# A change to a kernel

A Trainium2 kernel in raw Bass. Each change is traced through the code before it is run; then its result is given, and at the end why.

## The inputs

From the reference program:

~~~python
kernel_name = 'mk_seq_preln_d1_jaxref_r8_30298d'
_drawn_inputs = setup_inputs
def setup_inputs(seed: int=0):
    np.random.seed(seed)
    _w = jnp.asarray
    def _L0_attn_setup():
        import jax, jax.numpy as jnp
        import numpy as np
        D_MODEL = 128
        N_HEADS = 16
        D_HEAD = D_MODEL // N_HEADS
        B, L = (2, 256)
        key = jax.random.key(seed)
        ks = jax.random.split(key, 9)
        s = 1.0 / np.sqrt(D_MODEL)
        inp = {'x': jax.random.normal(ks[0], (B, L, D_MODEL), dtype=jnp.float32)}
        for i, name in enumerate(['wq', 'wk', 'wv', 'wo']):
            inp[name + '_w'] = jax.random.normal(ks[1 + 2 * i], (D_MODEL, D_MODEL), dtype=jnp.float32) * s
            inp[name + '_b'] = jax.random.normal(ks[2 + 2 * i], (D_MODEL,), dtype=jnp.float32) * 0.01
        return inp
    _L0_attn_in = _L0_attn_setup()
    def _L0_ffn_setup():
        import jax, jax.numpy as jnp
        import numpy as np
        NUM_EXPERTS = 8
        TOP_K = 2
        key = jax.random.key(seed)
        ks = jax.random.split(key, 6)
        B, S, D, H, E = (4, 128, 128, 256, NUM_EXPERTS)
        x = jax.random.normal(ks[0], (B, S, D), dtype=jnp.float32)
        Wg = jax.random.normal(ks[1], (D, E), dtype=jnp.float32) * 0.02
        W1 = jax.random.normal(ks[2], (E, D, H), dtype=jnp.float32) * 0.02
        b1 = jax.random.normal(ks[3], (E, H), dtype=jnp.float32) * 0.02
        W2 = jax.random.normal(ks[4], (E, H, D), dtype=jnp.float32) * 0.02
        b2 = jax.random.normal(ks[5], (E, D), dtype=jnp.float32) * 0.02
        return {'x': x, 'Wg': Wg, 'W1': W1, 'b1': b1, 'W2': W2, 'b2': b2}
    _L0_ffn_in = _L0_ffn_setup()
    _d = {'L0_attn_x': _L0_attn_in['x'], 'L0_attn_wq_w': _L0_attn_in['wq_w'], 'L0_attn_wq_b': _L0_attn_in['wq_b'], 'L0_attn_wk_w': _L0_attn_in['wk_w'], 'L0_attn_wk_b': _L0_attn_in['wk_b'], 'L0_attn_wv_w': _L0_attn_in['wv_w'], 'L0_attn_wv_b': _L0_attn_in['wv_b'], 'L0_attn_wo_w': _L0_attn_in['wo_w'], 'L0_attn_wo_b': _L0_attn_in['wo_b'], 'L0_ffn_Wg': _L0_ffn_in['Wg'], 'L0_ffn_W1': _L0_ffn_in['W1'], 'L0_ffn_b1': _L0_ffn_in['b1'], 'L0_ffn_W2': _L0_ffn_in['W2'], 'L0_ffn_b2': _L0_ffn_in['b2']}
    _x0 = _d['L0_attn_x']
    _d['L0_attn_x'] = jax.random.normal(jax.random.fold_in(jax.random.key(seed), 1), (8, 512, 128), dtype=_x0.dtype)
    del _x0
    return _d
def setup_inputs(seed=0):
    import zlib
    import numpy as np
    out = dict(_drawn_inputs(seed))
    spreads = {}
    factors = {'L0_attn_wq_b': 5.877,
     'L0_attn_wk_b': 8.0,
     'L0_attn_wv_b': 8.0,
     'L0_attn_wo_b': 200.0,
     'L0_ffn_Wg': 21.42,
     'L0_ffn_W1': 24.238,
     'L0_ffn_b1': 178.831,
     'L0_ffn_W2': 8.0,
     'L0_ffn_b2': 200.0}
    for name, (base, spread) in spreads.items():
        noise = np.random.default_rng([zlib.crc32(name.encode()), seed]).standard_normal(out[name].shape)
        drawn = base * np.exp(spread * noise) if base else spread * noise
        out[name] = jnp.asarray(drawn.astype(out[name].dtype))
    for name, factor in factors.items():
        out[name] = (out[name] * factor).astype(out[name].dtype)
    return out
~~~

## The kernel

This version passes the check below. Parts that the changes do not touch are left out, as marked.

~~~python
from contextlib import ExitStack
import concourse.bass as bass
from concourse import mybir
ALU = mybir.AluOpType
ACT = mybir.ActivationFunctionType
AX_X = mybir.AxisListType.X
F32 = mybir.dt.float32
BF16 = mybir.dt.bfloat16
I32 = mybir.dt.int32
U32 = mybir.dt.uint32
P = 128
HEADS = 16
DH = P // HEADS
EPS = 1e-5
def wait(eng, sem, value, most=None):
    if isinstance(value, int):
        value = value if most is None else min(value, most)
        if value <= 0:
            return
    eng.wait_ge(sem, value)
def tile_slots(stages, n_tiles):
    lags = [lag for lag, _ in stages]
    for s in range(min(lags), n_tiles + max(lags)):
# ... lines 24 to 30 stand in the diff
    N = B * T
    TOKENS = N * P
# ... lines 33 to 46 stand in the diff
    EARLY = READ
    LATE = BLOCKS - EARLY
    EARLY_AFTER = 3
    FINAL_AT = 4
    assert EARLY <= G and EARLY * P + E * (P - 1) <= SEEN * T * P * K
    RING = 4
    OUTER_RING = 3
    QKV_RING = 2 * T
    AHEAD = [range(0, T), range(T, 2 * T), range(2 * T, N)]
    assert D == P and T == 4 and H == HC * P
    with ExitStack() as ctx:
        def sb(name, shape, dt=F32):
            return ctx.enter_context(nc.sbuf_tensor(name, shape, dt))
        def sem(name):
            return ctx.enter_context(nc.semaphore(name))
        dispatched = nc.dram_tensor("dispatched", [PAD_BLOCK + P, ROW], F32, kind="Internal").ap()
        returned = nc.dram_tensor("returned", [K * TOKENS, D], F32, kind="Internal").ap()
# ... lines 64 to 67 left out
        ident = sb("ident", [P, P])
        causal = sb("causal", [P, P])
        earlier = sb("earlier", [P, P], BF16)
        ones = sb("ones", [P, P], BF16)
        headmask = sb("headmask", [P, P])
        expert_no = sb("expert_no", [P, E])
        region_of = sb("region_of", [1, E])
        region_h = sb("region_h", [P, E], BF16)
# ... lines 76 to 88 stand in the diff
        w2_sb = sb("w2_sb", [P, HC, E * D])
        b2_rows = sb("b2_rows", [P, E * D])
# ... lines 91 to 95 left out
        x_sb = sb("x_sb", [P, N * D])
        eps = sb("eps", [P, 1])
# ... lines 98 to 103 stand in the diff
        back = sb("back", [P, N * K * D])
        xn = sb("xn", [P, RING, D])
        xnT = sb("xnT", [P, RING, P])
        qT = sb("qT", [P, T, P])
        qkv = sb("qkv", [P, QKV_RING, 3 * D])
# ... lines 109 to 111 left out
        o_sb = sb("o_sb", [P, RING, D])
        oT = sb("oT", [P, RING, P])
        stats2 = sb("stats2", [P, N, 6])
# ... lines 115 to 128 stand in the diff
        slot = sb("slot", [P, N * K], I32)
        seen_i = sb("seen_i", [1, E], I32)
# ... lines 131 to 148 left out
        xt = sb("xt", [P, G, ROW])
        xT = sb("xT", [P, W, P])
        w1_of = sb("w1_of", [P, W, H])
        hT = sb("hT", [P, W, HC, P])
# ... lines 153 to 170 stand in the diff
        passed, fills, ident_done, masks_done, ids_done, consts = (
            sem("passed"), sem("fills"), sem("ident_done"), sem("masks_done"), sem("ids_done"), sem("consts"))
        x_in = [sem(f"x_in{b}") for b in range(B)]
        w_qkv_in, w_o_in, w_g_in, w_ffn = sem("w_qkv_in"), sem("w_o_in"), sem("w_g_in"), sem("w_ffn")
        bias_in, bias_step, bias_done = sem("bias_in"), sem("bias_step"), sem("bias_done")
        eps_done, first_done = sem("eps_done"), sem("first_done")
        stats_raw, stats_done, log1_done, rstd_done, norm_done = sem("stats_raw"), sem("stats_done"), sem("log1_done"), sem("rstd_done"), sem("norm_done")
        xn_done, T1_done, xnT_done = sem("xn_done"), sem("T1_done"), sem("xnT_done")
        qkv_mm, qkv_done, qT_mm, qT_done = sem("qkv_mm"), sem("qkv_done"), sem("qT_mm"), sem("qT_done")
        outer_done, run_done, kv_done, state_done = sem("outer_done"), sem("run_done"), sem("kv_done"), sem("state_done")
        prod_done, o_done, oT_mm, oT_done = sem("prod_done"), sem("o_done"), sem("oT_mm"), sem("oT_done")
# ... lines 182 to 190 stand in the diff
        first_dispatch_done, seen_mm, seen_done, early_step, early_done, table_zero = (
            sem("first_dispatch_done"), sem("seen_mm"), sem("seen_done"), sem("early_step"), sem("early_done"), sem("table_zero"))
        cnt_mm, table_step, end_row_done, table_done, pads_done = sem("cnt_mm"), sem("table_step"), sem("end_row_done"), sem("table_done"), sem("pads_done")
        xt_in = [sem(f"xt_in{t}") for t in range(G)]
        TX_done, xT_done, w1_done, h_mm, hT_done, y_mm, y_done = (
            sem("TX_done"), sem("xT_done"), sem("w1_done"), sem("h_mm"), sem("hT_done"), sem("y_mm"), sem("y_done"))
        return_done = [sem(f"return_done{t}") for t in range(G)]
        back_in = [sem(f"back_in{b}") for b in range(B)]
        first_added, both_added = sem("first_added"), sem("both_added")
        stored = sem("stored")
        b2_in, b2_step, b2_done = sem("b2_in"), sem("b2_step"), sem("b2_done")
        def tile(g):
            return x_sb[:, g * P:(g + 1) * P]
        def states(g):
            return (T - 1) * (g // T) + g % T if g >= 0 else 0
        def returns(t):
# ... lines 207 to 212 stand in the diff
            return ap.partition_broadcast(P)
        x_t = x.rearrange("b (t p) d -> b p t d", p=P)
        out_t = out.rearrange("b (t p) d -> b p t d", p=P)
        back_t = returned.rearrange("(b t p k) d -> b p t (k d)", b=B, t=T, k=K)
# ... lines 217 to 225 left out
        @block.sync
        def _(sp):
# ... lines 228 to 239 stand in the diff
                sp.dma_start(w2_sb[:, c, :].rearrange("p (e d) -> p e d", e=E),
                             w2[:, c * P:(c + 1) * P, :].rearrange("e p d -> p e d")).then_inc(w_ffn, 16)
            sp.wait_ge(b2_step, 1)
            for part in range(3):
                sp.dma_start(b2_rows[32 * part:32 * part + 1, :], b2.rearrange("(one n) -> one n", one=1)).then_inc(b2_in, 16)
            sp.wait_ge(consts, N_CONSTS)
            sp.wait_ge(fills, N_FILLS)
            sp.dma_start(dispatched[PAD_BLOCK:PAD_BLOCK + P, :], padding[:, :]).then_inc(pads_done, 16)
            sp.wait_ge(b2_step, 6)
            for part, piece in enumerate((b2_high, b2_middle, b2_low)):
                sp.dma_start(b2_parts[32 * part:32 * part + 1, :], piece[32 * part:32 * part + 1, :]).then_inc(b2_done, 16)
            row_of = {}
            def load_block(n):
                if n % READ == 0:
                    row_of.update(enumerate(read(mybir.EngineType.SP, row_at[0:1, n:min(n + READ, BLOCKS)], PAD_BLOCK), n))
                wait(sp, return_done[n % G], 16 * (n // G))
                sp.dma_start(xt[:, n % G, :], dispatched[bass.ds(row_of[n], P), :]).then_inc(xt_in[n % G], 16)
            sp.wait_ge(early_done, 4)
            sp.wait_ge(first_dispatch_done, 16 * SEEN * T * K)
# ... lines 259 to 275 left out
        def _(pool):
# ... lines 277 to 298 left out
            def outer_product(g):
# ... lines 300 to 312 left out
            def split_bias(g):
# ... lines 314 to 316 left out
                if g == 9:
                    pool.wait_ge(b2_step, 3)
                    pool.tensor_tensor(b2_rest[:, :], b2_rows[:, :], b2_high[:, :], ALU.subtract).then_inc(b2_step, 1)
# ... lines 320 to 322 left out
                if g == 11:
                    pool.wait_ge(b2_step, 5)
                    pool.tensor_tensor(b2_low[:, :], b2_rest[:, :], b2_middle[:, :], ALU.subtract).then_inc(b2_step, 1)
# ... lines 326 to 338 stand in the diff
                pool.indirect_dma_start(
                    out=returned[:, :], out_offset=bass.IndirectOffsetOnAxis(ap=xt[:, n % G, D:D + 1].bitcast(I32), axis=0),
                    in_=y_sb[:, n % G, :], in_offset=None,
                    bounds_check=K * TOKENS - 1, oob_is_err=False).then_inc(return_done[n % G], 16)
            tile_slots([(0, send_back)], BLOCKS)
        @block.scalar
        def _(act):
# ... lines 346 to 352 stand in the diff
            def deviation1(n):
                own = AHEAD[n]
                act.wait_ge(stats_done, own.stop)
# ... lines 356 to 370 stand in the diff
                act.activation(xn[:, g % RING, :], tile(g), ACT.Identity, bias=norm[:, g, 1:2],
                               scale=norm[:, g, 0:1]).then_inc(xn_done, 1)
            def xnT_out(g):
                wait(act, T1_done, g + 1)
                wait(act, qkv_mm, g + 1 - RING)
                act.activation(xnT[:, g % RING, :], ps_T1, ACT.Identity).then_inc(xnT_done, 1)
            def qkv_out(g):
                old = g - QKV_RING
                wait(act, qkv_mm, g + 1)
# ... lines 380 to 393 stand in the diff
                act.activation(rows[:, g, :, 0:D], tile(g).unsqueeze(1).to_broadcast([P, K, D]), ACT.Identity,
                               bias=norm2[:, g, 1:2], scale=norm2[:, g, 0:1]).then_inc(rows_done, 1)
            def qT_out(g):
                if g % T == 0:
                    return
                wait(act, qT_mm, states(g))
                wait(act, oT_mm, g + 1 - T)
                act.activation(qT[:, g % T, :], ps_qT, ACT.Identity).then_inc(qT_done, 1)
            def oT_out(g):
# ... lines 403 to 415 stand in the diff
            def bias_registers(n):
                if n == EARLY:
# ... lines 418 to 420 left out
            def xT_out(n):
                wait(act, TX_done, n + 1)
                wait(act, h_mm, n + 1 - W)
                act.activation(xT[:, n % W, :], ps_x[n % 2], ACT.Identity).then_inc(xT_done, 1)
# ... lines 425 to 430 left out
            tile_slots([(1, xT_out), (3, hT_out), (-3, bias_registers)], BLOCKS)
# ... lines 432 to 435 left out
        def _(dve):
# ... lines 437 to 451 left out
            def mean1_out(b):
                own = range(b * T, (b + 1) * T)
                dve.wait_ge(x_in[b], 16)
                for g in own:
                    dve.bn_stats(stats[:, g, :], tile(g)).then_inc(stats_raw, 1)
                for g in own:
                    dve.wait_ge(stats_raw, g + 1)
                    dve.bn_aggr(mv[:, g, :], stats[:, g, :]).then_inc(stats_done, 1)
            def scale1_out(n):
                own = AHEAD[n]
                dve.wait_ge(rstd_done, n + 1)
                dve.scalar_tensor_tensor(out=norm[:, own.start:own.stop, 1], in0=mv[:, own.start:own.stop, 0], scalar=-1.0,
                                         in1=norm[:, own.start:own.stop, 0], op0=ALU.mult, op1=ALU.mult).then_inc(norm_done, 1)
            def scales_ahead(g):
                if g == 2:
# ... lines 467 to 473 stand in the diff
                dve.bn_stats(stats2[:, g, :], tile(g)).then_inc(stats2_raw, 1)
# ... lines 475 to 483 stand in the diff
                wait(dve, o_done, g - 1)
                q = heads(qkv[:, g % QKV_RING, 0:D]).unsqueeze(2).to_broadcast([P, HEADS, DH, DH])
                run = ps_run[g % 2].rearrange("p u f -> p (u f)").rearrange("p (h b a) -> p h b a", h=HEADS, b=DH)
                dve.tensor_tensor(prod[:, g % 2, :].rearrange("p (h b a) -> p h b a", h=HEADS, b=DH), run, q,
                                  ALU.mult).then_inc(prod_done, 1)
            def state_out(g):
                if g % T == 0:
                    return
                wait(dve, kv_done, states(g))
                wait(dve, oT_mm, g + 1 - T)
                dve.tensor_tensor(state[:, g % T, :], ps_state, headmask[:, :], ALU.mult).then_inc(state_done, 1)
            def attend_sum(g):
                wait(dve, prod_done, g + 1)
                wait(dve, oT_mm, g + 1 - RING)
                dve.tensor_reduce(o_sb[:, g % RING, :], prod[:, g % 2, :].rearrange("p (f a) -> p f a", a=DH),
                                  AX_X, ALU.add).then_inc(o_done, 1)
            def over_e(ap):
                return ap[:, :].unsqueeze(2).to_broadcast([P, T, E])
# ... lines 502 to 516 stand in the diff
                for u in range(T):
                    wait(dve, top_done, T * b + u + 1)
# ... lines 519 to 538 stand in the diff
                wait(dve, picked_done, b + 1)
                wait(dve, before_done, b + 1)
                with nc.allow_low_precision("whole numbers up to 64 are exact in bfloat16"):
                    dve.tensor_reduce(picked[:, b + 1, T, :], picked[:, b, :, :].rearrange("p t e -> p e t"),
                                      AX_X, ALU.add).then_inc(before_done, 1)
            def places(g):
# ... lines 545 to 548 left out
                if b == SEEN:
                    dve.wait_ge(seen_mm, 1)
                    dve.tensor_copy(seen_i[:, :], ps_seen).then_inc(seen_done, 1)
                dve.tensor_tensor(place_of[:, :, :, :], pick[:, :, :, :], ps_place.unsqueeze(2).to_broadcast([P, T, K, E]),
                                  ALU.mult).then_inc(placeof_done, 1)
                wait(dve, placeof_done, b + 1)
# ... lines 555 to 560 stand in the diff
                dve.wait_ge(consts, N_CONSTS)
                dve.wait_ge(seen_done, 1)
# ... lines 563 to 567 left out
                dve.tensor_tensor_scan(end_full[:, :], one_row[:, :], n_full[:, :], 0.0, ALU.mult, ALU.add).then_inc(early_step, 1)
# ... lines 569 to 571 left out
                dve.tensor_tensor(past[:, 0:EARLY, :], block_no[:, 0:EARLY].unsqueeze(2).to_broadcast([1, EARLY, E]),
                                  end_early[:, 1:E + 1].unsqueeze(1).to_broadcast([1, EARLY, E]), ALU.is_ge).then_inc(early_step, 1)
                dve.tensor_tensor(n_early[:, 0:E], end_early[:, 1:E + 1], end_early[:, 0:E], ALU.subtract).then_inc(early_step, 1)
                dve.wait_ge(early_step, 6)
                dve.tensor_scalar(early_jump[:, :], n_early[:, 0:E], -float(P), float(REGION), ALU.mult, ALU.add).then_inc(early_step, 1)
                dve.tensor_scalar(first_row[:, :], n_early[:, 0:1], float(P), None, ALU.mult).then_inc(early_step, 1)
                dve.tensor_reduce(expert_f[:, 0:EARLY], past[:, 0:EARLY, :], AX_X, ALU.add).then_inc(early_step, 1)
# ... lines 579 to 589 left out
            def final_table(n):
# ... lines 591 to 600 left out
                dve.tensor_tensor(n_rest[:, :], n_blocks[:, :], n_early[:, 0:E], ALU.subtract).then_inc(table_step, 1)
                dve.tensor_tensor(n_moved[:, :], n_blocks[:, :], n_early[:, 1:E + 1], ALU.subtract).then_inc(table_step, 1)
                dve.wait_ge(table_step, 5)
                dve.tensor_tensor_scan(end_block[:, :], one_row[:, :], n_rest[:, :], 0.0, ALU.mult, ALU.add).then_inc(table_step, 1)
                dve.tensor_scalar(jump[:, :], n_moved[:, :], -float(P), float(REGION), ALU.mult, ALU.add).then_inc(table_step, 1)
                dve.wait_ge(table_step, 7)
                dve.tensor_tensor(past[:, EARLY:BLOCKS, :], block_no[:, 0:LATE].unsqueeze(2).to_broadcast([1, LATE, E]),
                                  end_block[:, :].unsqueeze(1).to_broadcast([1, LATE, E]), ALU.is_ge).then_inc(table_step, 1)
                dve.wait_ge(table_step, 8)
                dve.tensor_reduce(expert_f[:, EARLY:BLOCKS], past[:, EARLY:BLOCKS, :], AX_X, ALU.add).then_inc(table_step, 1)
                dve.wait_ge(table_step, 9)
                dve.tensor_tensor(skipped[:, EARLY:BLOCKS, :], past[:, EARLY:BLOCKS, :],
                                  jump[:, :].unsqueeze(1).to_broadcast([1, LATE, E]), ALU.mult).then_inc(table_step, 1)
                experts_out(EARLY, BLOCKS, table_done)
                dve.wait_ge(table_step, 10)
                dve.tensor_reduce(row_f[:, EARLY:BLOCKS], skipped[:, EARLY:BLOCKS, :], AX_X, ALU.add).then_inc(table_step, 1)
                dve.wait_ge(table_step, 11)
                dve.tensor_tensor(row_f[:, EARLY:BLOCKS], row_f[:, EARLY:BLOCKS], block_row[:, 0:LATE], ALU.add).then_inc(table_step, 1)
# ... lines 619 to 624 stand in the diff
            dve.tensor_copy(bias_high[:, :], bias_bc[:, :]).then_inc(bias_step, 1)
            dve.wait_ge(bias_step, 3)
            dve.tensor_tensor(bias_rest[:, :], bias_bc[:, :], bias_high[:, :], ALU.subtract).then_inc(bias_step, 1)
            dve.tensor_copy(bias_parts[0:1, :], bias_high[0:1, :]).then_inc(bias_done, 1)
            dve.wait_ge(bias_step, 4)
            dve.tensor_copy(bias_middle[:, :], bias_rest[:, :]).then_inc(bias_step, 1)
            dve.wait_ge(bias_step, 5)
            dve.tensor_copy(bias_parts[32:33, :], bias_middle[32:33, :]).then_inc(bias_done, 1)
            dve.tensor_tensor(bias_parts[64:65, :], bias_rest[64:65, :], bias_middle[64:65, :], ALU.subtract).then_inc(bias_done, 1)
            mean1_out(1)
            scale1_out(1)
            for b in range(2, B):
# ... lines 637 to 646 stand in the diff
            def registers(n):
                if n == EARLY:
# ... lines 649 to 653 left out
                wait(dve, h_mm, n + 1 - W)
                dve.tensor_copy(w1_of[:, n % W, :], w1_sb[:, bass.ds(w1_from[n], H)]).then_inc(w1_done, 1)
# ... lines 656 to 662 stand in the diff
                y_b = back[:, b * T * K * D:(b + 1) * T * K * D].rearrange("p (t k d) -> p t k d", t=T, k=K)
                dve.wait_ge(back_in[b], 16)
                dve.tensor_tensor(x2_b, x2_b, y_b[:, :, 0, :], ALU.add).then_inc(first_added, 1)
                dve.wait_ge(first_added, b + 1)
                dve.tensor_tensor(x2_b, x2_b, y_b[:, :, 1, :], ALU.add).then_inc(both_added, 1)
        @block.tensor
        def _(pe):
# ... lines 670 to 698 stand in the diff
                          start=(u % T == 0), stop=True, skip_group_check=True).then_inc(kv_done, 1)
            def running_sums(g):
# ... lines 701 to 706 left out
                                   start=True, stop=True)
                mm.then_inc(run_done, 1)
# ... lines 709 to 716 stand in the diff
                    mm = pe.matmul(ps_oT, state[:, g % T, :], qT[:, g % T, :], start=False, stop=True)
                mm.then_inc(oT_mm, 1)
# ... lines 719 to 740 stand in the diff
                b = g // T
                if b == 0:
# ... lines 743 to 749 stand in the diff
                    pe.matmul(ps_place[:, u + 1:T, :], ones[:, :],
                              picked[:, b, u, :].unsqueeze(1).to_broadcast([P, T - 1 - u, E]),
                              start=False, stop=False, skip_group_check=True)
                pe.matmul(ps_place, ones[:, :], picked[:, b, T, :].unsqueeze(1).to_broadcast([P, T, E]),
                          start=False, stop=False, skip_group_check=True)
                pe.matmul(ps_place, ones[:, :], region_h[:, :].unsqueeze(1).to_broadcast([P, T, E]),
                          start=False, stop=True, skip_group_check=True).then_inc(place_mm, 1)
                if b == SEEN:
# ... lines 758 to 765 stand in the diff
            pe.wait_ge(early_done, 4)
            pe.wait_ge(w_ffn, (2 + HC) * 16)
            w2_from = {}
            def registers(n):
# ... lines 770 to 773 left out
            def transpose_x(n):
                pe.wait_ge(xt_in[n % G], 16 * (n // G + 1))
                wait(pe, xT_done, n - 1)
                pe.transpose(ps_x[n % 2], xt[:, n % G, 0:D], ident[:, :]).then_inc(TX_done, 1)
# ... lines 778 to 785 left out
            def output(n):
                wait(pe, hT_done, HC * (n + 1))
                wait(pe, y_done, n - 1)
                for c in range(HC):
                    pe.matmul(ps_y[n % 2], hT[:, n % W, c, :], w2_sb[:, c, bass.ds(w2_from[n], D)], start=(c == 0), stop=False)
                wait(pe, b2_done, 3 * 16)
                pe.matmul(ps_y[n % 2], ones[:, :], b2_parts[:, bass.ds(w2_from[n], D)], start=False, stop=True).then_inc(y_mm, 1)
            tile_slots([(2, hidden), (0, transpose_x), (4, output), (-3, registers)], BLOCKS)
_OUT = (8, 512, 128)
def kernel(L0_attn_x, L0_attn_wq_w, L0_attn_wq_b, L0_attn_wk_w, L0_attn_wk_b, L0_attn_wv_w, L0_attn_wv_b,
           L0_attn_wo_w, L0_attn_wo_b, L0_ffn_Wg, L0_ffn_W1, L0_ffn_b1, L0_ffn_W2, L0_ffn_b2):
    import numpy as np
    import concourse.bacc as bacc
    from concourse.bass_utils import run_bass_kernel_spmd
    arrays = {
        "x": L0_attn_x,
# ... lines 802 to 807 stand in the diff
        "b1": np.asarray(L0_ffn_b1).reshape(-1, 128).T,
        "w2": L0_ffn_W2,
        "b2": np.asarray(L0_ffn_b2).reshape(-1),
    }
    arrays = {name: np.ascontiguousarray(a) for name, a in arrays.items()}
# ... lines 813 to 816 left out
    preln_linear_attention_moe(nc, out=out, **args)
    result = run_bass_kernel_spmd(nc, [arrays], core_ids=[0])
    return result.results[0]["out"]
~~~

## The check

Each version is built for the chip and then run in the instruction-level simulator with its race detector on. The run must end, and the outputs must be finite and agree with the reference within bounds. A version can fail by a data race, a semaphore race, a deadlock, NaN or inf, wrong values, a read of memory that it has not written, or a refusal by the build. The simulator fills memory that was never written with NaN and refuses most reads of bytes that still belong to an earlier tile. The race detector takes semaphore waits and drains, with what follows from them, as order. Queue order serves between TensorE's matmuls and transposes, except in the row-tile case below; on another engine it does not order a compute instruction's write after an earlier compute instruction's read, whatever the distance. It also counts as data races, when nothing orders them, two engines on one PSUM bank and 32-partition quadrant, reads included; two matmuls from different row tiles of one tiling mode into one bank and quadrant; and two Pool instructions in which different Q7 cores both read or both write the same 16 partitions, the cores being counted from each operand's start partition. A wait on an engine's compute instruction covers its earlier compute instructions. Most reads of SBUF or PSUM bytes last written under another tensor's name are refused, padding included.

## Change 1, to the kernel above

~~~diff
--- before.py
+++ after.py
@@ -24,7 +24,7 @@
         for lag, stage in stages:
             if 0 <= s - lag < n_tiles:
                 stage(s - lag)
-def preln_linear_attention_moe(nc, x, w_qkv, b_qkv, w_o, b_o, w_gate, w1, b1, w2, b2, out):
+def preln_linear_attention_moe(nc, x, w_qkv, b_qkv, w_o, w_o_rows, b_o, w_gate, w1, b1, w2, b2, out):
     B, L, D = x.shape
     E, _, H = w1.shape
     T = L // P
@@ -33,14 +33,16 @@
     HC = H // P
     OUTER = D * DH
     K = 2
-    ROW = D + 2
+    ROW = D + 3
+    PROJ = 3 * D + E
+    ATT = E + D
+    BIAS = PROJ + ATT
     REGION = TOKENS + P
     PAD_BLOCK = E * REGION
     NOWHERE = K * TOKENS
     G = 16
     W = 4
     READ = 16
-    STATE_AFTER = 7
     BLOCKS = (K * TOKENS + E * (P - 1)) // P
     TABLE = -(-BLOCKS // READ) * READ
     SEEN = 3
@@ -76,13 +78,19 @@
         block_no = sb("block_no", [1, BLOCKS])
         block_row = sb("block_row", [1, BLOCKS])
         padding = sb("padding", [P, ROW])
-        wqkv_sb = sb("wqkv_sb", [P, 3 * D])
-        bias_bc = sb("bias_bc", [P, 4 * D])
-        bias_high = sb("bias_high", [P, 4 * D], BF16)
-        bias_rest = sb("bias_rest", [P, 4 * D])
-        bias_middle = sb("bias_middle", [P, 4 * D], BF16)
-        bias_parts = sb("bias_parts", [P, 4 * D], BF16)
-        wo_sb = sb("wo_sb", [P, D])
+        wqkv_sb = sb("wqkv_sb", [P, PROJ])
+        center = sb("center", [P, P])
+        w_o_rows_sb = sb("w_o_rows_sb", [P, D])
+        b_o_col = sb("b_o_col", [P, 1])
+        bias_bc = sb("bias_bc", [P, BIAS])
+        bias_high = sb("bias_high", [P, BIAS], BF16)
+        bias_rest = sb("bias_rest", [P, BIAS])
+        bias_middle = sb("bias_middle", [P, BIAS], BF16)
+        bias_parts = sb("bias_parts", [P, BIAS], BF16)
+        wo_sb = sb("wo_sb", [P, ATT])
+        gate_b_high = sb("gate_b_high", [P, E], BF16)
+        gate_b_rest = sb("gate_b_rest", [P, E])
+        gate_b_middle = sb("gate_b_middle", [P, E], BF16)
         wg_sb = sb("wg_sb", [P, E])
         w1_sb = sb("w1_sb", [P, E * H])
         b1_col = sb("b1_col", [P, E * HC])
@@ -98,6 +106,9 @@
         first_log = sb("first_log", [P, 1])
         log1 = sb("log1", [P, N])
         log2 = sb("log2", [P, N])
+        std1 = sb("std1", [P, N])
+        negmean = sb("negmean", [P, N])
+        gx = sb("gx", [P, N, E])
         stats = sb("stats", [P, N, 6])
         mv = sb("mv", [P, N, 2])
         norm = sb("norm", [P, N, 2])
@@ -115,14 +126,13 @@
         mv2 = sb("mv2", [P, N, 2])
         norm2 = sb("norm2", [P, N, 2])
         rows = sb("rows", [P, N, K, ROW])
-        xn2T = sb("xn2T", [P, RING, P])
         gmax = sb("gmax", [P, T])
         shifted = sb("shifted", [P, T, E])
         expd = sb("expd", [P, T, E])
         gsum = sb("gsum", [P, T])
-        grec = sb("grec", [P, T])
         top = sb("top", [P, T, E])
         top_i = sb("top_i", [P, T, E], U32)
+        top_f = sb("top_f", [P, T, K])
         pick = sb("pick", [P, T, K, E])
         picked = sb("picked", [P, B + 1, T + 1, E], BF16)
         place_of = sb("place_of", [P, T, K, E])
@@ -153,18 +163,18 @@
         y_sb = sb("y_sb", [P, G, D])
         ps = ctx.enter_context(nc.psum_tensor("ps", [P, 8, 512], F32))
         ps_run = [ps[:, 2:4, :], ps[:, 4:6, :]]
-        ps_qkv = ps[:, 0, 0:3 * D]
-        ps_lg = ps[:, 0, 3 * D:3 * D + T * E].rearrange("p (t e) -> p t e", t=T)
+        ps_lg = ps[:, 0, 0:T * E].rearrange("p (t e) -> p t e", t=T)
+        ps_place = ps[:, 0, T * E + D:2 * T * E + D].rearrange("p (t e) -> p t e", t=T)
+        ps_cnt = ps[0:1, 0, 2 * T * E + D:2 * T * E + D + E]
+        ps_seen = ps[0:1, 0, 2 * T * E + D + E:2 * T * E + D + 2 * E]
+        ps_gate = ps[:, 0, 0:E]
+        ps_gate_o = ps[:, 0, E:2 * E]
+        ps_gate_b = ps[:, 0, 2 * E:3 * E]
         ps_state = ps[:, 1, 0:D]
-        ps_expert = ps[:, 1, D:D + E]
         ps_T1 = ps[:, 6, 0:P]
         ps_qT = ps[:, 6, P:2 * P]
         ps_oT = ps[:, 6, 2 * P:3 * P]
-        ps_T2 = ps[:, 6, 3 * P:4 * P]
-        ps_att = ps[:, 7, 0:P]
-        ps_place = ps[:, 7, P:P + T * E].rearrange("p (t e) -> p t e", t=T)
-        ps_cnt = ps[0:1, 7, P + T * E:P + T * E + E]
-        ps_seen = ps[0:1, 7, P + T * E + E:P + T * E + 2 * E]
+        ps_qkv = ps[:, 7, 0:PROJ]
         ps_x = [ps[:, u, 0:P] for u in range(2)]
         ps_h = [ps[:, 2 + u, 0:H] for u in range(2)]
         ps_y = [ps[:, 4 + u, 0:D] for u in range(2)]
@@ -182,9 +192,12 @@
         att_mm, x2_done = sem("att_mm"), sem("x2_done")
         stats2_raw, stats2_done, log2_done, rstd2_done, norm2_done = (
             sem("stats2_raw"), sem("stats2_done"), sem("log2_done"), sem("rstd2_done"), sem("norm2_done"))
-        rows_done, T2_done, xn2T_done, lg_mm = sem("rows_done"), sem("T2_done"), sem("xn2T_done"), sem("lg_mm")
+        rows_done, gx_done, std1_done, negmean_done = sem("rows_done"), sem("gx_done"), sem("std1_done"), sem("negmean_done")
+        center_done, gate_mm, gate_done, gate_o_mm, gate_o_done, gate_b_step, gate_b_done = (
+            sem("center_done"), sem("gate_mm"), sem("gate_done"), sem("gate_o_mm"), sem("gate_o_done"), sem("gate_b_step"), sem("gate_b_done"))
+        logits_done, topf_done = sem("logits_done"), sem("topf_done")
         gmax_done, shift_done, exp_done, gsum_done = sem("gmax_done"), sem("shift_done"), sem("exp_done"), sem("gsum_done")
-        expert_done, grec_done, top_done, topi_done = sem("expert_done"), sem("grec_done"), sem("top_done"), sem("topi_done")
+        top_done, topi_done = sem("top_done"), sem("topi_done")
         chosen_done, pick_done, picked_done, before_done, place_mm = (
             sem("chosen_done"), sem("pick_done"), sem("picked_done"), sem("before_done"), sem("place_mm"))
         placeof_done, slot_done, dispatch_done = sem("placeof_done"), sem("slot_done"), sem("dispatch_done")
@@ -207,6 +220,9 @@
             return (BLOCKS - t - 1) // G + 1
         def batches(g):
             return (g + 1) // T if g >= 0 else 0
+        def ps_out(g):
+            at = g % T * E
+            return ps[:, 0, at:at + ATT]
         def heads(ap):
             return ap.rearrange("p (h a) -> p h a", h=HEADS)
         def bcast(ap):
@@ -228,12 +244,14 @@
             def load_x(b):
                 return sp.dma_start(x_sb[:, b * T * D:(b + 1) * T * D].rearrange("p (t d) -> p t d", t=T), x_t[b])
             load_x(0).then_inc(x_in[0], 16)
-            sp.dma_start(wqkv_sb[:, :], w_qkv).then_inc(w_qkv_in, 16)
+            sp.dma_start(wg_sb[:, :], w_gate).then_inc(w_g_in, 16)
+            sp.dma_start(wqkv_sb[:, 0:3 * D], w_qkv).then_inc(w_qkv_in, 16)
             load_x(1).then_inc(x_in[1], 16)
-            sp.dma_start(wo_sb[:, :], w_o).then_inc(w_o_in, 16)
+            sp.dma_start(wo_sb[:, E:ATT], w_o).then_inc(w_o_in, 16)
+            sp.dma_start(w_o_rows_sb[:, :], w_o_rows).then_inc(w_o_in, 16)
+            sp.dma_start(b_o_col[:, :], b_o.rearrange("(d one) -> d one", one=1)).then_inc(w_o_in, 16)
             for b in range(2, B):
                 load_x(b).then_inc(x_in[b], 16)
-            sp.dma_start(wg_sb[:, :], w_gate).then_inc(w_g_in, 16)
             sp.dma_start(w1_sb[:, :].rearrange("d (e h) -> d e h", e=E), w1.rearrange("e d h -> d e h")).then_inc(w_ffn, 16)
             sp.dma_start(b1_col[:, :], b1).then_inc(w_ffn, 16)
             for c in range(HC):
@@ -326,13 +344,13 @@
             def dispatch(g):
                 wait(pool, slot_done, batches(g - g % T + T - 1))
                 wait(pool, rows_done, g + 1)
-                wait(pool, chosen_done, g + 1)
+                wait(pool, chosen_done, 2 * batches(g - g % T + T - 1))
                 apart(pool)
                 for k in range(K):
                     pool.indirect_dma_start(
                         out=dispatched[:, :], out_offset=bass.IndirectOffsetOnAxis(ap=slot[:, g * K + k:g * K + k + 1], axis=0),
                         in_=rows[:, g, k, :], in_offset=None).then_inc(first_dispatch_done if g < SEEN * T else dispatch_done, 16)
-            tile_slots([(16, dispatch), (0, outer_product), (0, split_bias)], N)
+            tile_slots([(10, dispatch), (0, outer_product), (0, split_bias)], N)
             def send_back(n):
                 wait(pool, y_done, n + 1)
                 apart(pool)
@@ -346,7 +364,7 @@
             act.wait_ge(bias_step, 1)
             for part in range(3):
                 act.dma_start(bias_bc[32 * part:32 * part + 1, 0:3 * D], b_qkv.rearrange("(one n) -> one n", one=1)).then_inc(bias_in, 16)
-                act.dma_start(bias_bc[32 * part:32 * part + 1, 3 * D:4 * D], b_o.rearrange("(one n) -> one n", one=1)).then_inc(bias_in, 16)
+                act.dma_start(bias_bc[32 * part:32 * part + 1, PROJ + E:BIAS], b_o.rearrange("(one n) -> one n", one=1)).then_inc(bias_in, 16)
             act.wait_ge(eps_done, 1)
             act.preload_act_table_set("natural_log_exp_and_others")
             act.activation(first_log[:, :], eps[:, :], ACT.Ln).then_inc(first_done, 1)
@@ -356,15 +374,27 @@
                 act.activation(log1[:, own.start:own.stop], mv[:, own.start:own.stop, 1], ACT.Ln, bias=eps[:, 0:1]).then_inc(log1_done, 1)
                 act.wait_ge(log1_done, n + 1)
                 act.activation(norm[:, own.start:own.stop, 0], log1[:, own.start:own.stop], ACT.Exp, scale=-0.5).then_inc(rstd_done, 1)
+                act.activation(std1[:, own.start:own.stop], log1[:, own.start:own.stop], ACT.Exp, scale=0.5).then_inc(std1_done, 1)
             def deviations_ahead(g):
                 if g == 0 or g == 3:
                     deviation1(1 if g == 0 else 2)
+            def gate_weights_out(g):
+                if g == 0:
+                    act.wait_ge(gate_o_mm, 1)
+                    act.activation(wo_sb[:, 0:E], ps_gate_o, ACT.Identity).then_inc(gate_o_done, 1)
             def variance_log2(g):
                 wait(act, stats2_done, g + 1)
                 act.activation(log2[:, g:g + 1], mv2[:, g, 1:2], ACT.Ln, bias=eps[:, 0:1]).then_inc(log2_done, 1)
             def scale2_out(g):
                 wait(act, log2_done, g + 1)
                 act.activation(norm2[:, g, 0:1], log2[:, g:g + 1], ACT.Exp, scale=-0.5).then_inc(rstd2_done, 1)
+            def negative_mean2(g):
+                wait(act, stats2_done, g + 1)
+                act.activation(negmean[:, g:g + 1], mv2[:, g, 0:1], ACT.Identity, scale=-1.0).then_inc(negmean_done, 1)
+            def shift2_out(g):
+                wait(act, rstd2_done, g + 1)
+                wait(act, negmean_done, g + 1)
+                act.activation(norm2[:, g, 1:2], norm2[:, g, 0:1], ACT.Identity, scale=negmean[:, g:g + 1]).then_inc(norm2_done, 1)
             def normalize(g):
                 wait(act, norm_done, 1 + (g >= AHEAD[1].start) + (g >= AHEAD[2].start))
                 wait(act, T1_done, g + 1 - RING)
@@ -380,14 +410,18 @@
                 wait(act, outer_done, old + 1)
                 wait(act, prod_done, old + 1)
                 wait(act, kv_done, states(old - old % T + T - 1))
-                act.activation(qkv[:, g % QKV_RING, :], ps_qkv, ACT.Identity).then_inc(qkv_done, 1)
+                act.activation(qkv[:, g % QKV_RING, :], ps_qkv[:, 0:3 * D], ACT.Identity).then_inc(qkv_done, 1)
+                wait(act, std1_done, 1 + (g >= AHEAD[1].start) + (g >= AHEAD[2].start))
+                act.activation(gx[:, g, :], ps_qkv[:, 3 * D:PROJ], ACT.Identity, scale=std1[:, g:g + 1]).then_inc(gx_done, 1)
             def exponentials(g):
                 if g % T < T - 1:
                     return
                 wait(act, shift_done, batches(g))
+                wait(act, rstd2_done, g + 1)
                 wait(act, topi_done, g + 1 - T)
                 wait(act, gsum_done, batches(g) - 1)
-                act.activation(expd[:, :, :], shifted[:, :, :], ACT.Exp).then_inc(exp_done, 1)
+                for u in range(T):
+                    act.activation(expd[:, u, :], shifted[:, u, :], ACT.Exp, scale=norm2[:, g + 1 - T + u, 0:1]).then_inc(exp_done, 1)
             def rows_out(g):
                 wait(act, norm2_done, g + 1)
                 wait(act, x2_done, g + 1)
@@ -403,13 +437,11 @@
                 wait(act, oT_mm, g + 1)
                 wait(act, att_mm, g + 1 - RING)
                 act.activation(oT[:, g % RING, :], ps_oT, ACT.Identity).then_inc(oT_done, 1)
-            def xn2T_out(g):
-                wait(act, T2_done, g + 1)
-                wait(act, lg_mm, g + 1 - RING)
-                act.activation(xn2T[:, g % RING, :], ps_T2, ACT.Identity).then_inc(xn2T_done, 1)
             deviation1(0)
-            tile_slots([(10, variance_log2), (12, exponentials), (10, scale2_out), (2, qkv_out), (11, xn2T_out), (1, xnT_out), (6, qT_out), (10, rows_out),
-                        (0, normalize), (7, oT_out), (0, deviations_ahead)], N)
+            act.wait_ge(gate_mm, 1)
+            act.activation(wqkv_sb[:, 3 * D:PROJ], ps_gate, ACT.Identity).then_inc(gate_done, 1)
+            tile_slots([(7, shift2_out), (2, qkv_out), (5, oT_out), (1, xnT_out), (0, normalize), (2, gate_weights_out), (6, variance_log2), (6, scale2_out),
+                        (6, exponentials), (4, qT_out), (7, rows_out), (6, negative_mean2), (0, deviations_ahead)], N)
             act.wait_ge(early_done, 4)
             act.wait_ge(w_ffn, (2 + HC) * 16)
             bias_at = {}
@@ -467,7 +499,7 @@
                     scale1_out(2)
             def add_residual(g):
                 wait(dve, att_mm, g + 1)
-                dve.tensor_tensor(tile(g), ps_att, tile(g), ALU.add).then_inc(x2_done, 1)
+                dve.tensor_tensor(tile(g), ps_out(g)[:, E:ATT], tile(g), ALU.add).then_inc(x2_done, 1)
             def stats2_out(g):
                 wait(dve, x2_done, g + 1)
                 apart(dve)
@@ -475,9 +507,6 @@
             def mean2_out(g):
                 wait(dve, stats2_raw, g + 1)
                 dve.bn_aggr(mv2[:, g, :], stats2[:, g, :]).then_inc(stats2_done, 1)
-            def shift2_out(g):
-                wait(dve, rstd2_done, g + 1)
-                dve.tensor_scalar(norm2[:, g, 1:2], mv2[:, g, 0:1], -1.0, norm2[:, g, 0:1], ALU.mult, ALU.mult).then_inc(norm2_done, 1)
             def attend(g):
                 wait(dve, run_done, g + 1)
                 wait(dve, qkv_done, g + 1)
@@ -502,15 +531,19 @@
             def softmax_start(g):
                 if g % T < T - 1:
                     return
-                wait(dve, lg_mm, g + 1)
+                b = g // T
+                wait(dve, att_mm, g + 1)
+                wait(dve, gx_done, g + 1)
+                dve.tensor_tensor(ps_lg, ps_lg, gx[:, b * T:(b + 1) * T, :], ALU.add).then_inc(logits_done, 1)
+                wait(dve, logits_done, b + 1)
                 dve.tensor_reduce(gmax[:, :], ps_lg, AX_X, ALU.max).then_inc(gmax_done, 1)
-                wait(dve, gmax_done, batches(g))
+                wait(dve, gmax_done, b + 1)
                 dve.tensor_tensor(shifted[:, :, :], ps_lg, over_e(gmax), ALU.subtract).then_inc(shift_done, 1)
             def softmax_end(g):
                 if g % T < T - 1:
                     return
                 b = g // T
-                wait(dve, exp_done, b + 1)
+                wait(dve, exp_done, T * (b + 1))
                 for u in range(T):
                     dve.max(top[:, u, :], expd[:, u, :]).then_inc(top_done, 1)
                 dve.tensor_reduce(gsum[:, :], expd[:, :, :], AX_X, ALU.add).then_inc(gsum_done, 1)
@@ -519,20 +552,16 @@
                     apart(dve)
                     dve.max_index(top_i[:, u, :], top[:, u, :], expd[:, u, :]).then_inc(topi_done, 1)
                 wait(dve, topi_done, g + 1)
-                wait(dve, expert_done, 1)
-                if g + STATE_AFTER < N:
-                    wait(dve, kv_done, states(g + STATE_AFTER))
-                dve.tensor_tensor(pick[:, :, :, :], top_i[:, :, 0:K].unsqueeze(3).to_broadcast([P, T, K, E]),
-                                  ps_expert.unsqueeze(1).unsqueeze(1).to_broadcast([P, T, K, E]),
-                                  ALU.is_equal).then_inc(pick_done, 1)
+                dve.tensor_copy(top_f[:, :, :], top_i[:, :, 0:K]).then_inc(topf_done, 1)
+                wait(dve, ids_done, 1)
+                dve.tensor_copy(rows[:, g + 1 - T:g + 1, :, D + 1], top[:, :, 0:K]).then_inc(chosen_done, 1)
                 wait(dve, gsum_done, b + 1)
-                dve.reciprocal(grec[:, :], gsum[:, :]).then_inc(grec_done, 1)
-                wait(dve, grec_done, b + 1)
-                wait(dve, ids_done, 1)
+                dve.reciprocal(rows[:, g + 1 - T:g + 1, :, D + 2], gsum[:, :].unsqueeze(2).to_broadcast([P, T, K])).then_inc(chosen_done, 1)
+                wait(dve, topf_done, b + 1)
                 for u in range(T):
-                    dve.tensor_scalar(rows[:, g + 1 - T + u, :, D + 1], top[:, u, 0:K], grec[:, u:u + 1], None,
-                                      ALU.mult).then_inc(chosen_done, 1)
-                wait(dve, pick_done, b + 1)
+                    for k in range(K):
+                        dve.tensor_scalar(pick[:, u, k, :], expert_no[:, :], top_f[:, u, k:k + 1], None, ALU.is_equal).then_inc(pick_done, 1)
+                wait(dve, pick_done, T * K * (b + 1))
                 with nc.allow_low_precision("zero or one is exact in bfloat16"):
                     dve.tensor_reduce(picked[:, b, 0:T, :], pick[:, :, :, :].rearrange("p t k e -> p t e k"),
                                       AX_X, ALU.add).then_inc(picked_done, 1)
@@ -555,6 +584,19 @@
                 with nc.allow_low_precision("a single term of each sum is not zero"):
                     dve.tensor_reduce(slot[:, b * T * K:(b + 1) * T * K].rearrange("p (t k) -> p t k", t=T), place_of[:, :, :, :],
                                       AX_X, ALU.add).then_inc(slot_done, 1)
+            def gate_bias(g):
+                if g != 0:
+                    return
+                dve.wait_ge(gate_o_mm, 1)
+                dve.tensor_copy(gate_b_high[:, :], ps_gate_b).then_inc(gate_b_step, 1)
+                dve.wait_ge(gate_b_step, 1)
+                dve.tensor_tensor(gate_b_rest[:, :], ps_gate_b, gate_b_high[:, :], ALU.subtract).then_inc(gate_b_step, 1)
+                dve.tensor_copy(bias_parts[0:1, PROJ:PROJ + E], gate_b_high[0:1, :]).then_inc(gate_b_done, 1)
+                dve.wait_ge(gate_b_step, 2)
+                dve.tensor_copy(gate_b_middle[:, :], gate_b_rest[:, :]).then_inc(gate_b_step, 1)
+                dve.wait_ge(gate_b_step, 3)
+                dve.tensor_copy(bias_parts[32:33, PROJ:PROJ + E], gate_b_middle[32:33, :]).then_inc(gate_b_done, 1)
+                dve.tensor_tensor(bias_parts[64:65, PROJ:PROJ + E], gate_b_rest[64:65, :], gate_b_middle[64:65, :], ALU.subtract).then_inc(gate_b_done, 1)
             def early_table(g):
                 if g != N - 1:
                     return
@@ -619,6 +661,8 @@
                 dve.wait_ge(table_step, 12)
                 dve.tensor_scalar(row_at[:, EARLY:BLOCKS], row_f[:, EARLY:BLOCKS], first_row[:, 0:1], float(PAD_BLOCK),
                                   ALU.add, ALU.min).then_inc(table_done, 1)
+            dve.wait_ge(ident_done, 1)
+            dve.tensor_scalar(center[:, :], ident[:, :], -1.0 / D, None, ALU.add).then_inc(center_done, 1)
             mean1_out(0)
             scale1_out(0)
             dve.wait_ge(bias_in, 6 * 16)
@@ -637,10 +681,8 @@
                 mean1_out(b)
             dve.wait_ge(masks_done, 3)
             dve.wait_ge(consts, 4)
-            dve.tensor_copy(ps_expert, expert_no[:, :]).then_inc(expert_done, 1)
-            tile_slots([(6, stats2_out), (6, mean2_out), (5, add_residual), (9, softmax_end), (1, attend_sum),
-                        (8, softmax_start), (0, attend), (0, scales_ahead), (9, places), (6, shift2_out),
-                        (2, state_out), (EARLY_AFTER, early_table)], N)
+            tile_slots([(0, gate_bias), (0, scales_ahead), (0, state_out), (2, attend_sum), (1, attend), (5, places), (3, add_residual), (3, stats2_out),
+                        (4, softmax_end), (3, mean2_out), (3, softmax_start), (EARLY_AFTER, early_table)], N)
             dve.wait_ge(early_done, 4)
             dve.wait_ge(w_ffn, (2 + HC) * 16)
             w1_from = {}
@@ -656,7 +698,8 @@
             def y_out(n):
                 wait(dve, y_mm, n + 1)
                 wait(dve, return_done[n % G], 16 * (n // G))
-                dve.tensor_scalar(y_sb[:, n % G, :], ps_y[n % 2], xt[:, n % G, D + 1:D + 2], None, ALU.mult).then_inc(y_done, 1)
+                dve.tensor_scalar(y_sb[:, n % G, :], ps_y[n % 2], xt[:, n % G, D + 1:D + 2], xt[:, n % G, D + 2:D + 3],
+                                  ALU.mult, ALU.mult).then_inc(y_done, 1)
             tile_slots([(5, y_out), (0, w1_out), (0, final_table), (-3, registers)], BLOCKS)
             for b in range(B):
                 x2_b = x_sb[:, b * T * D:(b + 1) * T * D].rearrange("p (t d) -> p t d", t=T)
@@ -670,29 +713,34 @@
             def transpose1(g):
                 wait(pe, xn_done, g + 1)
                 wait(pe, xnT_done, g)
-                wait(pe, oT_done, g - 6)
+                wait(pe, qT_done, states(g - 4))
                 pe.transpose(ps_T1, xn[:, g % RING, :], ident[:, :]).then_inc(T1_done, 1)
             def project(g):
                 wait(pe, xnT_done, g + 1)
-                wait(pe, qkv_done, g)
-                wait(pe, shift_done, batches(g - 10))
+                wait(pe, gx_done, g)
+                if g == 0:
+                    pe.wait_ge(gate_done, 1)
                 pe.matmul(ps_qkv, xnT[:, g % RING, :], wqkv_sb[:, :], start=True, stop=False)
                 wait(pe, bias_done, 4)
-                pe.matmul(ps_qkv, ones[:, :], bias_parts[:, 0:3 * D], start=False, stop=True).then_inc(qkv_mm, 1)
+                pe.matmul(ps_qkv, ones[:, :], bias_parts[:, 0:PROJ], start=False, stop=True).then_inc(qkv_mm, 1)
             def q_transposed(g):
                 if g % T == 0:
                     return
                 wait(pe, qkv_done, g + 1)
-                wait(pe, xnT_done, g + 5, N)
+                wait(pe, xnT_done, g + 4, N)
                 wait(pe, qT_done, states(g) - 1)
-                wait(pe, xn2T_done, g - 5)
                 pe.transpose(ps_qT, qkv[:, g % QKV_RING, 0:D], ident[:, :]).then_inc(qT_mm, 1)
+            def gate_weights(g):
+                if g != 0:
+                    return
+                pe.wait_ge(gate_done, 1)
+                pe.wait_ge(w_o_in, 3 * 16)
+                pe.matmul(ps_gate_o, w_o_rows_sb[:, :], wqkv_sb[:, 3 * D:PROJ], start=True, stop=True)
+                pe.matmul(ps_gate_b, b_o_col[:, :].to_broadcast([P, P]), wqkv_sb[:, 3 * D:PROJ], start=True, stop=True).then_inc(gate_o_mm, 1)
             def sum_state(g):
                 if g % T == 0:
                     return
                 u = g - 1
-                if g == 1:
-                    pe.wait_ge(expert_done, 1)
                 wait(pe, qkv_done, g)
                 wait(pe, state_done, states(g) - 1)
                 pe.matmul(ps_state, qkv[:, u % QKV_RING, D:2 * D], qkv[:, u % QKV_RING, 2 * D:3 * D],
@@ -709,8 +757,7 @@
             def o_transposed(g):
                 wait(pe, o_done, g + 1)
                 wait(pe, oT_done, g)
-                wait(pe, qT_done, states(min(g + 1, N - 1)))
-                wait(pe, xn2T_done, g - 3)
+                wait(pe, qT_done, states(g))
                 mm = pe.matmul(ps_oT, o_sb[:, g % RING, :], ident[:, :], start=True, stop=(g % T == 0))
                 if g % T:
                     wait(pe, state_done, states(g))
@@ -719,22 +766,13 @@
             def project_out(g):
                 wait(pe, oT_done, g + 1)
                 wait(pe, x2_done, g)
+                if g % T == 0:
+                    wait(pe, shift_done, g // T)
                 if g == 0:
-                    pe.wait_ge(w_o_in, 16)
-                pe.matmul(ps_att, oT[:, g % RING, :], wo_sb[:, :], start=True, stop=False)
-                pe.matmul(ps_att, ones[:, :], bias_parts[:, 3 * D:4 * D], start=False, stop=True).then_inc(att_mm, 1)
-            def transpose2(g):
-                wait(pe, rows_done, g + 1)
-                wait(pe, oT_done, g + 4, N)
-                wait(pe, xn2T_done, g)
-                pe.transpose(ps_T2, rows[:, g, 0, 0:D], ident[:, :]).then_inc(T2_done, 1)
-            def gate(g):
-                wait(pe, xn2T_done, g + 1)
-                wait(pe, qkv_done, g + 10, N)
-                wait(pe, shift_done, batches(g - 1))
-                if g == 0:
-                    pe.wait_ge(w_g_in, 16)
-                pe.matmul(ps_lg[:, g % T, :], xn2T[:, g % RING, :], wg_sb[:, :], start=True, stop=True).then_inc(lg_mm, 1)
+                    pe.wait_ge(gate_o_done, 1)
+                    pe.wait_ge(gate_b_done, 3)
+                pe.matmul(ps_out(g), oT[:, g % RING, :], wo_sb[:, :], start=True, stop=False, skip_group_check=True)
+                pe.matmul(ps_out(g), ones[:, :], bias_parts[:, PROJ:BIAS], start=False, stop=True, skip_group_check=True).then_inc(att_mm, 1)
             def rank(g):
                 if g % T < T - 1:
                     return
@@ -743,7 +781,7 @@
                     pe.wait_ge(consts, 4)
                 wait(pe, picked_done, b + 1)
                 wait(pe, before_done, b + 1)
-                wait(pe, x2_done, g + 5, N)
+                wait(pe, x2_done, g + 2, N)
                 wait(pe, placeof_done, b)
                 pe.matmul(ps_place, earlier[:, :], picked[:, b, 0:T, :], start=True, stop=False, skip_group_check=True)
                 for u in range(T - 1):
@@ -758,8 +796,11 @@
                     pe.matmul(ps_seen, ones[:, 0:1], picked[:, SEEN, T, :], start=True, stop=True).then_inc(seen_mm, 1)
             pe.wait_ge(ident_done, 1)
             pe.wait_ge(w_qkv_in, 16)
-            tile_slots([(3, running_sums), (11, gate), (5, q_transposed), (7, o_transposed), (5, sum_state), (1, project),
-                        (0, transpose1), (10, transpose2), (7, project_out), (12, rank)], N)
+            pe.wait_ge(center_done, 1)
+            pe.wait_ge(w_g_in, 16)
+            pe.matmul(ps_gate, center[:, :], wg_sb[:, :], start=True, stop=True).then_inc(gate_mm, 1)
+            tile_slots([(5, project_out), (1, project), (1, sum_state), (7, rank), (0, transpose1), (4, o_transposed), (2, running_sums),
+                        (3, q_transposed), (0, gate_weights)], N)
             pe.wait_ge(before_done, B + 1)
             pe.wait_ge(placeof_done, B)
             pe.matmul(ps_cnt, ones[:, 0:1], picked[:, B, T, :], start=True, stop=True).then_inc(cnt_mm, 1)
@@ -802,6 +843,7 @@
         "w_qkv": np.concatenate([np.asarray(w).T for w in (L0_attn_wq_w, L0_attn_wk_w, L0_attn_wv_w)], axis=1),
         "b_qkv": np.concatenate([np.asarray(b) for b in (L0_attn_wq_b, L0_attn_wk_b, L0_attn_wv_b)]),
         "w_o": np.asarray(L0_attn_wo_w).T,
+        "w_o_rows": np.asarray(L0_attn_wo_w),
         "b_o": L0_attn_wo_b,
         "w_gate": L0_ffn_Wg,
         "w1": L0_ffn_W1,
~~~

### Trace

1. Hunks in order.
 - Signature gains `w_o_rows`. `ROW` = 131, `PROJ` = 392, `ATT` = 136, `BIAS` = 528, and `STATE_AFTER` goes.
 - SBUF: wider `wqkv_sb`, `wo_sb` and `bias_*`. New: `center`, `w_o_rows_sb`, `b_o_col`, `gate_b_*`, `std1`, `negmean`, `gx`, `top_f`.
 - PSUM: bank 0 now holds `ps_lg` 0:32, `ps_place` 160:192, `ps_cnt` 192:200, `ps_seen` 200:208, `ps_gate` 0:8, `ps_gate_o` 8:16 and `ps_gate_b` 16:24. `ps_qkv` moves to bank 7, columns 0:392.
 - Semaphores for the gate, logits and scales are added; those of the second transpose go. `ps_out(g)` is added.
 - SP and Activation loads, dispatch lag and its `chosen_done` count.
 - Activation: `gate_weights_out`, `negative_mean2`, `shift2_out`, `gx`, four scaled exponentials, new lags.
 - Vector: `add_residual`, `softmax_start`, `softmax_end`, `gate_bias`, `center`, `y_out`, new lags.
 - TensorE: `project`, `gate_weights`, `project_out`, changed waits and lags. The host adds `w_o_rows`.

2. The algebra. `center` is I − 1/128, so `ps_gate` is Wg with each column's mean removed. `xn @ gate` times `std1` = exp(0.5·log1) gives (x − mean) @ gate. `ps_gate_o` contracts over the output dimension of `w_o_rows_sb`, which is wo.T @ gate. `b_o_col` broadcast as the stationary operand gives b_o @ gate on every row. The sum lacks only the second deviation, and `scale=norm2[:, ..., 0:1]` in the exponential supplies it. The scale is positive, so the maximum and the order of experts survive. The factor 1/gsum moves to column D+2, which `y_out` multiplies in. The values agree.

3. Bias columns. `project` reads `bias_parts[:, 0:392]`, so 384:392 must be zero. Only 0:384 and 400:528 of `bias_bc` come from DMA; the fill of the rest is in left-out lines and is not guessed at. `gate_bias` writes 392:400, disjoint from that read. Does it race the earlier whole-row writes of `bias_parts`? Row 0 is covered by `bias_step` 5, and rows 32 and 64 by the `stats_raw` waits in `mean1_out(1)`, as a wait covers earlier instructions of the engine. `project_out(0)` waits for `gate_b_done` 3.

4. The columns of `ps_out`: g%T = 0, 1, 2, 3 writes 0:136, 8:144, 16:152, 24:160. Each keeps the logits of the tiles before it, and `ps_place` starts at 160. `start=True` clears bits over the whole bank, as the Trainium skill's PSUM page states, but each group in bank 0 is issued whole before the next begins. No partial sum is lost.

5. Steady state in bank 0. `rank(3)` runs in TensorE slot 10 after `project_out(5)` and waits for `x2_done` 5. Vector's `add_residual(5)` follows `places(3)`, which needs that rank. `project_out(6)` waits for `x2_done` 6, which covers the read of `ps_place` by `places(3)`. `project_out(4)` waits for `shift_done` 1, after the last read of `ps_lg`. These accesses are ordered.

6. Setup in bank 0. The first matmul into `ps_gate` increments `gate_mm`. Activation reads it and increments `gate_done`; `gate_weights` waits for that before it writes 8:24. So TensorE's write is ordered after Activation's first read.

7. Then there are two readers. Activation: `act.wait_ge(gate_o_mm, 1)`, then `act.activation(wo_sb[:, 0:E], ps_gate_o, ...)`. Vector: `dve.wait_ge(gate_o_mm, 1)`, then `dve.tensor_copy(gate_b_high[:, :], ps_gate_b)`, and after `gate_b_step` 1 a subtract that reads `ps_gate_b` again. Both ranges are in bank 0 and span all four quadrants. The columns differ, 8:16 against 16:24, but the collision rule goes by bank and quadrant, with two reads counted.

8. Does something else order them, Vector first? Activation reaches `gate_weights_out(0)` in slot 2, after slots 0 and 1, `qkv_out(0)`, `xnT_out(1)` and `normalize(2)`. `deviation1(1)` waits for `stats_done` 8, incremented by `mean1_out(1)` before Vector's slot loop. `qkv_out(0)` waits for `qkv_mm` 1, whose `project(0)` needs `xnT_done`, `gate_done` and `bias_done` 4, all available without `gate_bias`. `normalize(2)` needs only `norm_done` 1, incremented by `scale1_out(0)`. `xnT_out(1)` needs `T1_done` 2, which rests on `xn_done` and `xnT_done`. None of these follows `gate_b_step`.

9. Activation first? Vector issues `gate_bias(0)` first in slot 0. Its last wait on Activation before that is `rstd_done` 2 in `scale1_out(1)`, incremented in Activation's slot 0, two slots before the read. `masks_done` and `consts` do not rest on slot 2. `gate_o_done` is waited for only by TensorE in `project_out(0)`. The two reads are unordered in both directions; lagging one by two slots is not an order.

10. Deadlock. TensorE's `q_transposed(g)` in slot g+3 wants `xnT_done` g+4, from Activation's slot g+4. Before it stand `qkv_out(g+2)` and `oT_out(g-1)`, whose matmuls are issued earlier in TensorE's slot g+3. `transpose1(g)` wants `qT_done` for g−4, fed by slot g−1; the `variance_log2(g-6)` in front of that needs `project_out(g-6)`, also slot g−1. `scales_ahead(2)` wants `rstd_done` 3 from Activation's slot 3, which needs `project(1)`, `transpose1(2)` and `stats_done` 32, incremented before Vector's slot loop. `softmax_end(3)` in Vector's slot 7 wants Activation's slot 9, and `places(3)` in slot 8 wants TensorE's slot 10, whose `x2_done` 5 came in Vector's slot 7. No cycle appears.

11. Operands. The add on `ps_lg` has one PSUM input and one from SBUF, and its output is fp32. `qkv_out` writes `gx` for every tile before `softmax_start` reads it, held by `gx_done`. `dispatch` waits for `chosen_done` 2 per batch, matching one copy and one reciprocal. The exponentials count four per batch, matching `T * (b + 1)`, and `pick_done` counts eight.

12. Weighing. The values, counts and slot order hold up. The one fault is the pair of setup reads in bank 0 by Activation and Vector, released by the same `gate_o_mm` with no edge between them. It should be reported as a data race early in the run, whichever read happens to come first.

Verdict before the run: it fails with a data race (chance of passing: 8 in 100).

### Result

The version failed with a data race.

~~~text
PsumBankConflict: PSUM bank conflict (core 0): DVE READ(ps) and the earlier Activation READ(ps) both use PSUM bank 0, partitions 0-31, and nothing orders them: the earlier instruction is Activation instruction #22 and engine DVE is only synchronized with Activation instructions through #14.
Prior Instruction I-1560 : ACT Activation wait:S[gate_o_mm]>=1 out=[dt.float32@wo_sb_set:[[136, 128], [1, 8]]] in=[dt.float32@ps_set+8:[[4096, 128], [1, 8]], 0, 1, 0] func=ActivationFunctionType.Identity  update:S[gate_o_done]++1
Current Instruction I-4048 : DVE TensorCopy wait:S[gate_o_mm]>=1 out=[dt.bfloat16@gate_b_high_set:[[8, 128], [1, 8]]] in=[dt.float32@ps_set+16:[[4096, 128], [1, 8]]]  update:S[gate_b_step]++1
~~~

## Trying a fix

Step 7 found this: Activation reads `ps_gate_o` (`ps+8`) and Vector copies `ps_gate_b` (`ps+16`), both after `gate_o_mm` 1. Activation #22 must follow both Vector reads. Bank 6 has the same slip: for g >= 29, `q_transposed(g)` can collide with `oT_out(g-1)`, since `xnT_done` is capped at N.

~~~diff
--- before.py
+++ after.py
@@ -382,4 +382,5 @@
                 if g == 0:
                     act.wait_ge(gate_o_mm, 1)
+                    act.wait_ge(gate_b_step, 2)
                     act.activation(wo_sb[:, 0:E], ps_gate_o, ACT.Identity).then_inc(gate_o_done, 1)
             def variance_log2(g):
@@ -729,4 +730,5 @@
                 wait(pe, qkv_done, g + 1)
                 wait(pe, xnT_done, g + 4, N)
+                wait(pe, oT_done, g)
                 wait(pe, qT_done, states(g) - 1)
                 pe.transpose(ps_qT, qkv[:, g % QKV_RING, 0:D], ident[:, :]).then_inc(qT_mm, 1)
~~~

`gate_b_step` 2 comes after both Vector reads, and its third increment is ordered after the first two. `gate_bias(0)` needs nothing from Activation's slot 2, so no cycle arises. The `oT_done` wait follows `o_transposed(g-1)`, issued before it in the same slot, so it should not deadlock either. The remaining risk is a second fault in the rearranged slots that the early stop hid; a pass is more likely than not. Chance of passing: 75 in 100.

The patched version failed with a data race.

~~~text
PsumBankConflict: PSUM bank conflict (core 0): DVE READ(ps) and the earlier PE WRITE(ps) both use PSUM bank 0, partitions 0-31, and nothing orders them: the earlier instruction is PE instruction #386 and engine DVE is only synchronized with PE instructions through #385. Two engines may not access one 2048-byte PSUM bank within the same 32-partition quadrant at the same time, reads included and whether or not their bytes overlap (here partitions 0-127 on PE and 0-0 on DVE): the bank is one single-ported RAM per partition and the hardware does not arbitrate. On trn2 the NEFF runs to completion and NRT reports TRAINIUM_NC_ERROR_TYPE_PSUM_COLLISION (NRT_EXEC_COMPLETED_WITH_ERR, code 1004), a colliding read can return corrupted data and a colliding Activation or DVE write is mostly dropped; measured for every pairing of a PE write, an Activation read or write and a DVE read or write in one block, clean across quadrants and across banks. Order the two with a semaphore wait, or put them on different banks. (neuron-cc's scheduler fences such pairs, in a pass concourse does not run; Tile seri
~~~

### A second try, on top of the first

The setup race is gone: this run stops far later, at TensorE's #386. The message, cut at its end, has Vector reading partition 0 of bank 0 and TensorE writing all 128, with Vector synchronized through #385. Change 1 moved `ps_cnt` from bank 7 to bank 0. Likely #385 is the last matmul of `hidden(0)` and #386 is `transpose_x(2)` into `ps_x[0]`, also bank 0. That transpose waits for `xt_in`, which does not follow the read of `ps_cnt`, likely in `final_table`, after `early_done`. `ps_seen` is safe: `project_out(18)` waits for `x2_done` 18, after its read. A repair must separate the count from the expert phase. Bank 7 is unused there, while waiting for the late read could stall TensorE's pipeline.

~~~diff
--- before.py
+++ after.py
@@ -166,5 +166,5 @@
         ps_lg = ps[:, 0, 0:T * E].rearrange("p (t e) -> p t e", t=T)
         ps_place = ps[:, 0, T * E + D:2 * T * E + D].rearrange("p (t e) -> p t e", t=T)
-        ps_cnt = ps[0:1, 0, 2 * T * E + D:2 * T * E + D + E]
+        ps_cnt = ps[0:1, 7, PROJ:PROJ + E]
         ps_seen = ps[0:1, 0, 2 * T * E + D + E:2 * T * E + D + 2 * E]
         ps_gate = ps[:, 0, 0:E]
~~~

`ps_cnt` takes columns 392:400 of bank 7, past `ps_qkv`, and the bank's 512 columns hold it. Its matmul waits for `placeof_done` B; the last `softmax_start` before that waited for `gx_done` 32, so Activation's reads of `ps_qkv` are over. No later instruction writes bank 7, so the late read has nothing to meet. A further fault in the expert phase or in left-out lines could still show, but a pass is likely. Chance of passing: 85 in 100.

The patched version passed the check.

The run confirms that the three edits together pass; the patched version was not run on a chip. The setup wait and the move of `ps_cnt` cure the reported races. The `oT_done` wait was not tested alone. The first try's "must follow both Vector reads" is too strong: either order would do. The second guessed at left-out lines for #386 and `final_table`, marked likely.

## Why change 1 failed

The check text gives the rule: two engines on one PSUM bank and quadrant need an order, reads included. Before the change the products `ps_gate_o` and `ps_gate_b` did not exist, so the setup lines had no such pair.

The second fault falls under the same rule. A count that Vector reads late needs either an order between that read and each of TensorE's writes to that bank or a bank that the next phase leaves alone. Before the change `ps_cnt` was in bank 7, which the expert phase does not use; the change put it in the bank of `ps_x[0]`.

The result on a chip can be harmed. The Trainium skill's PSUM page reports that ScalarE and VectorE reads overlapping in one bank and quadrant raise `PSUM_COLLISION`, even at disjoint columns, and mostly return wrong data. Whether these two short reads would overlap in time was not run.

The trace in hindsight. The forecast of a data race was right, and steps 7 to 9 decided the first one.

Step 12 is false in "The one fault is the pair of setup reads". With that pair ordered, the second run stopped at a further bank 0 conflict, and moving `ps_cnt` out of the bank removed it. Step 1 listed the move of `ps_cnt`, but step 5 followed bank 0 only within the attention slots, not into the expert phase.

A third pair is likely. `q_transposed(29)` follows `o_transposed(28)` in TensorE's slot 32. Its wait `xnT_done, g + 4, N` is capped from 33 to 32, which is `xnT_out(31)` in Activation's slot 32. `oT_out(28)` reads `ps_oT` in slot 33, in the same bank 6. No printed wait of the failing version orders them, but `running_sums` is partly left out. The patched version has a wait for it, and no run showed the conflict. Step 10 used only the uncapped count.

Step 3 left the fill of `bias_bc` open, and those lines stay left out. The final pass supports it: `project` reads columns 384:392 of `bias_parts`, and memory never written would have held NaN.

To carry over. When PSUM regions are packed into one bank, list every access to the bank, and for each two by different engines in one quadrant find the waits that order them, two reads included. Two engines released by the same matmul semaphore are not ordered by it. Carry the list past the end of the loop, to the next phase that reuses the bank. Disjoint columns or a lag of two slots supply no order.
